# A change to a kernel

A Trainium2 kernel in raw Bass. Each change is traced through the code before it is run; then its result is given, and at the end why.

## The inputs

The reference program's inputs, by name, type and shape:

~~~text
L0_attn_x: float32 [8, 512, 256]
L0_attn_Wq: float32 [256, 1024]
L0_attn_Wk: float32 [256, 1024]
L0_attn_Wv: float32 [256, 1024]
L0_attn_W_pre_th: float32 [16, 16]
L0_attn_W_post_th: float32 [16, 16]
L0_attn_mem_k: float32 [16, 4, 64]
L0_attn_mem_v: float32 [16, 4, 64]
L0_attn_head_scale_params: float32 [1, 16, 1, 1]
L0_attn_Wg: float32 [256, 1024]
L0_attn_bg: float32 [1024]
L0_attn_Wo: float32 [1024, 256]
L0_ffn_cn_w1: float32 [256, 256]
L0_ffn_cn_b1: float32 [256]
L0_ffn_cn_w2: float32 [256, 128]
L0_ffn_cn_b2: float32 [128]
L0_ffn_cn_w3: float32 [128, 64]
L0_ffn_cn_b3: float32 [64]
L0_ffn_cn_w4: float32 [64, 1]
L0_ffn_cn_b4: float32 [1]
L0_ffn_gc_w1: float32 [256, 128]
L0_ffn_gc_b1: float32 [128]
L0_ffn_gc_w2: float32 [128, 64]
L0_ffn_gc_b2: float32 [64]
L0_ffn_gc_w3: float32 [64, 1]
L0_ffn_gc_b3: float32 [1]
L0_ffn_adaptive_range: float32 [1]
~~~

## The kernel

This version passes the check below. Parts that the changes do not touch are left out, as marked.

~~~python
import concourse.bass as bass
from concourse import mybir
import math
from contextlib import ExitStack
F32 = mybir.dt.float32
ALU = mybir.AluOpType
ACT = mybir.ActivationFunctionType
AX = mybir.AxisListType
B, N, D = 8, 512, 256
H, DH, MEM, TOPK = 16, 64, 4, 64
CYCLES = 3
P = 128
TPB = N // P
TILES = B * TPB
IG = 8
GPT = P // IG
GPB = N // IG
PAIRS = H // 2
HD = H * DH
J = N + MEM
HALF = P // 2
SBUFS = 8
EBUFS = 6
RBUFS = 4
# ... lines 25 to 33 stand in the diff
REDO_SBUFS = 6
REDO_LAG = 4
FMAX = float(3.4028234663852886e38)
LN_EPS = 1e-5
QK_SCALE = 10.0
I32 = mybir.dt.int32
# ... lines 40 to 46 stand in the diff
    lo, hi = -9.0, 9.0
    for _ in range(60):
        mid = (lo + hi) / 2
        lo, hi = (mid, hi) if 0.5 * (1 + math.erf(mid / math.sqrt(2))) < p else (lo, mid)
    return lo
def aim(g):
    seen = max(g * IG + MEM + (IG + 1) / 2, TARGET + 0.5)
    counted = g * IG + MEM
    z = max(normal_quantile(1 - TARGET / seen), -1.3)
    step = DAMP * math.sqrt(2 * math.pi) * math.exp(z * z / 2) / seen * max(seen / counted, 1.0)
    wanted = TARGET * min(counted / seen, 1.0)
    return z, step / 2, -z - step * (counted / 2 - wanted)
def tiles_of(dram, b):
    return dram[b * N:(b + 1) * N, :].rearrange("(t p) d -> p t d", p=P)
def ffn_phase(nc, tag, X, W, x_dram, out_dram, setup=None, ahead=(), reload=()):
    with ExitStack() as c:
        def sb(name, shape):
            return c.enter_context(nc.sbuf_tensor(f"{tag}_{name}", shape, F32))
        def sem(name):
            return c.enter_context(nc.semaphore(f"{tag}_{name}"))
        xn = [sb(f"xn{i}", [P, TPB, D]) for i in range(2)]
        stats = sb("stats", [P, 2, TPB, 6])
# ... lines 69 to 107 left out
        NU = CYCLES * B
# ... lines 109 to 111 left out
        uses = [("x", 0), ("x", 1)]
        for k in range(STEPS):
            if k < NU:
                uses.append(("w1", k))
            if k + 2 < B:
                uses.append(("x", k + 2))
            if 0 <= k - (NU - 2) < B:
                uses.append(("back", k - (NU - 2)))
        uses += [("back", b) for b in range(STEPS - NU + 2, B)]
        place = {u: i for i, u in enumerate(uses)}
        def wide(*u):
            return wide_bank[place[u] % 2]
        def wide_free(pe, *u):
# ... lines 125 to 127 left out
            what, j = uses[i]
# ... lines 129 to 135 left out
        def _(sp):
            if setup:
                setup.load_ffn(sp)
            else:
                for b in range(2):
                    sp.dma_start(X[:, b * TPB:(b + 1) * TPB, :], tiles_of(x_dram, b)).then_inc(x_loaded[part_of[b]], 16)
                for dst, src in reload:
                    sp.dma_start(dst, src).then_inc(weights_in, 16)
                for b in range(2, B):
                    sp.dma_start(X[:, b * TPB:(b + 1) * TPB, :], tiles_of(x_dram, b)).then_inc(x_loaded[part_of[b]], 16)
            if setup:
                setup.load_attention(sp)
            for dst, src in ahead:
                sp.dma_start(dst, src).then_inc(ahead_in, 16)
            for b in range(B):
                sp.wait_ge(x_added, b + 1)
                sp.dma_start(tiles_of(out_dram, b), X[:, b * TPB:(b + 1) * TPB, :]).then_inc(stored, 16)
# ... lines 153 to 156 left out
        def _(dve):
            done = [0]
            def step(ins):
# ... lines 160 to 162 left out
            def ln_stats(b):
# ... lines 164 to 173 left out
                nc.vector.tensor_scalar(mv[:, s, :, 1], mv[:, s, :, 1], LN_EPS, None, ALU.add).then_inc(stats_ready, 1)
# ... lines 175 to 187 left out
            def offsets(h):
                cols = slice(QUAD * h, QUAD * h + QUAD)
                dve.wait_ge(g_act, 3 * h + 3)
                nc.vector.tensor_scalar(offs[:, cols], gth[:, cols], W.sgn_ar07[:, 0:1], W.sgn01[:, 0:1], ALU.mult,
                                        ALU.add).then_inc(offs_ready, 1)
# ... lines 193 to 208 left out
            def add_back(b):
                dve.wait_ge(back_turned, b + 1)
                x = X[:, b * TPB:(b + 1) * TPB, :].rearrange("p t d -> p (t d)")
                nc.vector.scalar_tensor_tensor(out=x, in0=wide("back", b)[:, :, :].rearrange("p k n -> p (k n)"),
                                               scalar=0.5, in1=x, op0=ALU.mult, op1=ALU.add).then_inc(x_added, 1)
# ... lines 214 to 341 left out
        def _(act):
            def take_in(b):
                act.wait_ge(xn_turned, b + 1)
                for half in range(2):
                    nc.scalar.activation(ST[:, half, b, :], wide("x", b)[:, half, :], ACT.Identity,
                                         accum_out=xsum[:, half, b:b + 1]).then_inc(state_in, 1)
            def context(h, piece):
                cols = slice(QUAD * h, QUAD * h + QUAD)
                dst, rows, w_bias, scale, func = ((g1, P, W.gc_b1, 1.0 / N, ACT.Gelu), (g2, 64, W.gc_b2, 1.0, ACT.Gelu),
                                                  (gth, P, W.gc_b3h, 0.5, ACT.Tanh))[piece]
                act.wait_ge(g_mm, 3 * h + piece + 1)
                nc.scalar.activation(dst[0:rows, cols], bank2[0:rows, 0:QUAD], func, bias=w_bias[0:rows, 0:1],
                                     scale=scale).then_inc(g_act, 1)
            if setup:
                for b in range(B):
                    act.dma_start(X[:, b * TPB:(b + 1) * TPB, :], tiles_of(setup.x, b)).then_inc(x_loaded[part_of[b]], 16)
# ... lines 358 to 362 left out
            for k in range(STEPS):
# ... lines 364 to 367 left out
                if k < NU:
# ... lines 369 to 371 left out
                    for m in range(2):
                        act.wait_ge(w1_done, 2 * u + m + 1)
                        nc.scalar.activation(h1[u % 2][:, m, :], wide("w1", u)[:, m, :], ACT.Gelu,
                                             bias=W.cn_b1[:, m:m + 1]).then_inc(h1_ready, 1)
                if 0 <= k - 1 < NU:
# ... lines 377 to 380 left out
                    nc.scalar.activation(h2[u % 4][:, :], bank2[:, :], ACT.Gelu, bias=W.cn_b2[:, 0:1]).then_inc(h2_ready, 1)
                if 0 <= k - 2 < NU and k % 2:
# ... lines 383 to 386 left out
                    nc.scalar.activation(h3[pair % 2][:, :], bank3[:, :], ACT.Gelu, bias=W.cn_b3[:, 0:1]).then_inc(h3_ready, 1)
                if 0 <= k - 3 < NU and k % 2 == 0:
# ... lines 389 to 392 left out
                    nc.scalar.activation(tf[pair % 2][:, :, :], pair_out[:, :, :], ACT.Tanh, bias=W.cn_b4h[:, 0:1],
                                         scale=0.5).then_inc(tf_ready, 1)
# ... lines 395 to 400 left out
def place_weights(nc, ctx, W):
    def sb(name, shape):
        return ctx.enter_context(nc.sbuf_tensor(name, shape, F32))
    W.wide = {}
    W.cn_w3 = sb("cn_w3", [P, 64])
    W.cn_w4r = sb("cn_w4r", [P, P])
    W.cn_b1 = sb("cn_b1", [P, 2])
    W.cn_b2 = sb("cn_b2", [P, 1])
    W.cn_b3 = sb("cn_b3", [P, 1])
    W.cn_b4h = sb("cn_b4h", [P, 1])
    W.gc_w2 = sb("gc_w2", [P, 64])
    W.gc_w3r = sb("gc_w3r", [64, P])
    W.gc_b1 = sb("gc_b1", [P, 1])
    W.gc_b2 = sb("gc_b2", [64, 1])
    W.gc_b3h = sb("gc_b3h", [P, 1])
    W.sgn_ar07 = sb("sgn_ar07", [P, 1])
    W.sgn_ar03 = sb("sgn_ar03", [P, 1])
    W.sgn01 = sb("sgn01", [P, 1])
    W.ident = sb("ident", [P, P])
    W.neghalf = sb("neghalf", [P, 32])
    W.Wo = sb("Wo", [P, PAIRS, D])
    W.bgh = sb("bgh", [P, PAIRS])
    W.mixpre = sb("mixpre", [P, P])
    W.mixpost = sb("mixpost", [P, P])
    W.diagmask = sb("diagmask", [P, IG])
    W.half = sb("half", [P, 1])
    W.aim_first = sb("aim_first", [P, GPB])
    W.aim_slope = sb("aim_slope", [P, GPB])
    W.aim_base = sb("aim_base", [P, GPB])
    W.iotaM = sb("iotaM", [P, WINDOW])
    W.middle = sb("middle", [P, GPB])
    W.ones = sb("ones", [P, P])
    W.memkT = sb("memkT", [P, H, MEM])
def place_wide_weights(nc, ctx, W, tag, a):
    for name, shape in (("cn_w1", [P, 2, 256]), ("cn_w2", [P, 2, P]), ("gc_w1", [P, 2, P])):
        W.wide[name] = ctx.enter_context(nc.sbuf_tensor(f"{tag}_{name}", shape, F32))
    W.cn_w1, W.cn_w2, W.gc_w1 = (W.wide[n] for n in ("cn_w1", "cn_w2", "gc_w1"))
    return [(W.wide[n][:, :, :], a[n].rearrange("(k p) n -> p k n", p=P)) for n in ("cn_w1", "cn_w2", "gc_w1")]
class Setup:
    def __init__(self, nc, c, W, a, x1_dram):
        def tmp(name, shape):
            return c.enter_context(nc.sbuf_tensor(name, shape, F32))
        def sem(name):
            return c.enter_context(nc.semaphore(name))
        self.nc, self.W, self.x, self.x1_dram = nc, W, a["x"], x1_dram
# ... lines 446 to 458 left out
        self.row = tmp("row", [P, 1])
# ... lines 460 to 513 left out
    def load_ffn(self, sp):
        with self.nc.allow_non_contiguous_dma("small constants, once"):
            for dst, src in self.first:
                sp.dma_start(dst, src).then_inc(self.ffn_in, 16)
    def load_attention(self, sp):
        with self.nc.allow_non_contiguous_dma("small constants, once"):
            for dst, src in self.second:
                sp.dma_start(dst, src).then_inc(self.attn_in, 16)
# ... lines 522 to 525 left out
        nc, W = self.nc, self.W
# ... lines 527 to 538 left out
    def make_attention(self, pool):
        nc, W = self.nc, self.W
# ... lines 541 to 544 left out
        for i in range(GPB):
            nc.gpsimd.memset(W.middle[:, i:i + 1], group_width(i) / 2 - TARGET).then_inc(self.tables_made, 1)
# ... lines 547 to 556 left out
        nc, W, arc, sgn = self.nc, self.W, self.arc, self.sgn
# ... lines 558 to 570 left out
    def build_attention(self, dve):
        nc, W = self.nc, self.W
        wpre, wpost, hsc, mk, own, own2, row, rowi = (self.wpre, self.wpost, self.hsc, self.mk, self.own, self.own2,
# ... lines 574 to 619 left out
def group_width(n):
    return n % GPB * IG + IG + MEM
def attention_phase(nc, W, token_weights, a, x_dram, out_dram, again):
    with ExitStack() as c:
        def sb(name, shape, dtype=F32):
            return c.enter_context(nc.sbuf_tensor(name, shape, dtype))
        def sem(name):
            return c.enter_context(nc.semaphore(name))
        Wq, Wk, Wv, Wg = token_weights
        KT = sb("KT", [P, PAIRS, J])
# ... lines 630 to 642 left out
        SC = sb("SC", [P, IG, J])
        raw = [sb(f"raw{i}", [P, J]) for i in range(RAWS)]
        S = [sb(f"S{i}", [P, J]) for i in range(SBUFS)]
        near = [sb(f"near{i}", [P, J]) for i in range(2)]
        E = [sb(f"E{i}", [P, J]) for i in range(EBUFS)]
        junk_first = [sb(f"junk_first{i}", [P, J], mybir.dt.bfloat16) for i in range(2)]
        junk_side = [sb(f"junk_side{i}", [P, J], mybir.dt.bfloat16) for i in range(2)]
# ... lines 650 to 652 left out
        minus_thr = sb("minus_thr", [P, RING])
        below = sb("below", [P, RING])
# ... lines 655 to 660 left out
        rmax = sb("rmax", [P, RING])
# ... lines 662 to 670 left out
        def bank(name):
            return c.enter_context(nc.psum_tensor(name, [P, 512], F32))
        bankD = c.enter_context(nc.psum_tensor("bankD", [P, 2, 512], F32))
        bankB = [bank(f"bankB{i}") for i in range(2)]
        bankC = [bank(f"bankC{i}") for i in range(2)]
        bankM = bank("bankM")
        bankT = bank("bankT")
# ... lines 678 to 682 left out
        mixed = sem("mixed")
        S_out = sem("S_out")
        masked = sem("masked")
        below_done = sem("below_done")
        thr_moved = sem("thr_moved")
        thr_ready = sem("thr_ready")
        max_done = sem("max_done")
# ... lines 690 to 717 left out
        NT, NG, NU = TILES, TILES * GPT, 2 * TILES
        def half_width(u):
            return (u % (2 * TPB)) * HALF + HALF + MEM
        def wide(n):
            return min(group_width(n), 512)
        def is_wide(n):
            return group_width(n) > 512
        def score_steps(u, q):
            w = half_width(u)
            cuts = [(0, w)] if w <= 512 else [(0, w // 2), (w // 2, w)]
            return [("s", u, q, lo, hi) for lo, hi in cuts]
        def score_all(u):
            return [s for q in range(4) for s in score_steps(u, q)]
        def two(what, j):
            return [(what, j, 0), (what, j, 1)]
# ... lines 733 to 739 stand in the diff
            return None
        def early_values(t, g):
# ... lines 742 to 747 stand in the diff
            for g in range(0, GPT, 2):
# ... lines 749 to 772 stand in the diff
        place = {u: i for i, u in enumerate(uses)}
        assert len(place) == len(uses)
        before, last_use = {}, [0, 0]
        for i, u in enumerate(uses):
            banks = (0, 1) if u[0] == "s" else (u[2],)
            before[u] = max(last_use[d] for d in banks)
            for d in banks:
# ... lines 780 to 789 left out
        def is_ranked(n):
            return n % GPB >= FIRST_TOP
        def ranked_upto(n):
            if n < 0:
                return 0
            return n // GPB * (GPB - FIRST_TOP) + max(n % GPB + 1 - FIRST_TOP, 0)
        def ranked_in(n0):
            return [n for n in (n0, n0 + 1) if 0 <= n < NG and is_ranked(n)]
        def ring(ns):
            return slice(ns[0] % RING, ns[-1] % RING + 1)
        def col(n):
            return slice(n % RING, n % RING + 1)
# ... lines 802 to 805 left out
        def group(n):
            return slice(n % GPB, n % GPB + 1)
        @block.sync
        def _(sp):
            for t in range(XBUFS):
                sp.dma_start(xt[t][:, :], x_dram[t * P:(t + 1) * P, :]).then_inc(x_in[t], 16)
            for n in range(NG):
                u, g = divmod(n, IG)
                wait_read(sp, score_all(u)[-1])
                if n >= RAWS:
                    sp.wait_ge(mixed, n - RAWS + 1)
                w = group_width(n)
# ... lines 818 to 822 left out
                if t >= 0 and n % GPT == 6 and t + XBUFS < NT:
# ... lines 824 to 826 left out
            for t in range(NT - 3, NT):
                sp.wait_ge(x_added, t + 1)
                sp.dma_start(out_dram[t * P:(t + 1) * P, :], xt[t % XBUFS][:, :]).then_inc(x_out, 16)
            sp.wait_ge(x_out, 16 * NT)
        @block.tensor
        def _(pe):
# ... lines 833 to 839 left out
            def tokens(j, what, w, cols=slice(MEM, MEM + P), rows=P):
                wait_read(pe, ("xT", j, 0))
                if what in "vw":
                    pe.wait_ge(halo, j + 1)
                x = xnT[j % 2]
                for half in range(2):
                    def emit():
                        for k in range(2):
                            last = nc.tensor.matmul(bankD[0:rows, half, :], x[:, k, cols],
                                                    w[:, k, half * 512:half * 512 + 512], start=k == 0, stop=k == 1)
                        return last
                    pe_use(pe, (what, j, half), emit)
# ... lines 852 to 862 left out
            def turn_qk(j, i, what):
                pe.wait_ge(qk_ready, 2 * j + i + 1)
                for half in range(2):
                    def emit():
                        for q in range(4):
                            lo = (4 * half + q) * P
                            last = nc.tensor.transpose(bankD[:, half, q * P:(q + 1) * P], qk[:, i, lo:lo + P],
                                                       W.ident[:, :])
                        return last
                    pe_use(pe, (what, j, half), emit)
            def score(u, q):
                t, hh = divmod(u, 2)
                wait_read(pe, ("kT", t, 1))
                if u == 0:
                    pe.wait_ge(kmem, 2)
                for s in score_steps(u, q):
                    lo, hi = s[3:]
                    def emit():
                        for side_ in range(2):
                            for r in range(2):
                                rows, cols, pair = slice(64 * r, 64 * r + 64), slice(64 * side_, 64 * side_ + 64), 4 * side_ + q
                                last = nc.tensor.matmul(bankD[cols, r, 0:hi - lo],
                                                        QT[rows, pair, HALF * hh:HALF * hh + HALF], KT[rows, pair, lo:hi],
                                                        start=True, stop=True, skip_group_check=True)
                        return last
                    pe_use(pe, s, emit)
            def mix(n):
                pe.wait_ge(raw_in[n % RAWS], 16 * (n // RAWS + 1))
                if n >= 2:
                    pe.wait_ge(S_out, n - 1)
                last = nc.tensor.matmul(bankB[n % 2][:, 0:wide(n)], W.mixpre[:, :], raw[n % RAWS][:, 0:wide(n)],
                                        start=True, stop=True)
                if is_wide(n):
                    if n // GPT >= 2:
                        pe.wait_ge(x_added, n // GPT - 1)
                    last = nc.tensor.matmul(bankT[:, P:P + MEM], W.mixpre[:, :], raw[n % RAWS][:, 512:J],
                                            start=True, stop=True)
                last.then_inc(mixed, 1)
            def turn(n):
                t, g = divmod(n, GPT)
                pe.wait_ge(R_ready, n + 1)
                pe.wait_ge(E_zero, EBUFS * (n // GPB) + min(n % GPB, EBUFS - 1) + 1)
                if n >= 2:
                    pe.wait_ge(PT_out, n - 1)
                for jb in range(t % TPB + 1):
                    last = nc.tensor.matmul(bankC[n % 2][:, jb * P:(jb + 1) * P], E[n % EBUFS][:, jb * P:(jb + 1) * P],
                                            R[n % RBUFS][:, :], start=True, stop=True)
                if g == GPT - 1:
                    tail = (t % TPB + 1) * P
                    if t >= 2:
                        pe.wait_ge(x_added, t - 1)
                    last = nc.tensor.matmul(bankT[0:MEM, 0:P], E[n % EBUFS][:, tail:tail + MEM], R[n % RBUFS][:, :],
                                            start=True, stop=True)
                last.then_inc(turned, 1)
            def attend(u, pairs):
                t, hh = divmod(u, 2)
                if pairs[0] == 0:
# ... lines 920 to 923 left out
                    if hh:
                        wait_read(pe, ("w", t, 1) if t == NT - 1 else ("v", t + 1, 1))
# ... lines 926 to 944 left out
            def project(t):
# ... lines 946 to 948 left out
                pe.wait_ge(PT_out, min(GPT * (t + 2), NG))
                pe.wait_ge(S_out, min(GPT * (t + 2), NG))
                for q in range(PAIRS):
                    last = nc.tensor.matmul(bankT[:, D:2 * D], gate[t % GBUFS][:, q, :], W.Wo[:, q, :], start=q == 0,
                                            stop=q == PAIRS - 1)
                last.then_inc(projected, 1)
            xT(0)
            tokens(0, "q", Wq)
            tokens(0, "k", Wk)
            turn_qk(0, 0, "qT")
# ... lines 959 to 1005 stand in the diff
                        if what == "v":
                            tokens(j, "v", Wv, slice(0, P))
                        else:
                            tokens(j, "w", Wv, slice(P, P + MEM), MEM)
                if g == PROJECT_AT and 2 <= t < NT:
                    project(t - 2)
# ... lines 1012 to 1014 left out
            project(NT - 2)
            project(NT - 1)
            pe.wait_ge(flagged, B)
            nc.tensor.matmul(bankB[0][:, 0:B], W.ones[:, :], flag[:, :], start=True, stop=True).then_inc(flag_sum, 1)
        @block.scalar
        def _(act):
            def xT(j):
                if j >= 2:
                    wait_read(act, ("g", j - 2, 1))
                act_use(act, ("xT", j, 0), lambda: nc.scalar.copy(
                    xnT[j % 2][:, :, MEM:MEM + P], bankD[:, 0, 0:D].rearrange("p (k n) -> p k n", k=2)))
            def project_qk(j, i, what):
# ... lines 1027 to 1030 left out
                for half in range(2):
# ... lines 1032 to 1036 left out
                    act_use(act, (what, j, half), lambda: nc.scalar.copy(qk[:, i, cols], bankD[:, half, :]))
            def values(j, what, rows=P):
# ... lines 1039 to 1041 left out
                for half in range(2):
                    act_use(act, (what, j, half), lambda: nc.scalar.copy(
# ... lines 1044 to 1051 left out
            def gates(j):
                if j >= GBUFS:
                    act.wait_ge(projected, j - GBUFS + 1)
                for half in range(2):
                    def emit():
                        for q in range(4):
                            pair = 4 * half + q
                            last = nc.scalar.activation(gate[j % GBUFS][:, pair, :], bankD[:, half, q * P:(q + 1) * P],
                                                        ACT.Tanh, bias=W.bgh[:, pair:pair + 1], scale=0.5)
                        return last
                    act_use(act, ("g", j, half), emit)
            def qT(j):
                for half in range(2):
                    act_use(act, ("qT", j, half), lambda: nc.scalar.copy(
                        QT[:, 4 * half:4 * half + 4, :].rearrange("p q (u i g) -> p (q u) i g", u=2, i=IG),
                        bankD[:, half, :].rearrange("p (q g i) -> p q i g", q=8, i=IG)))
            def kT(j):
                t = j % TPB
                for half in range(2):
                    act_use(act, ("kT", j, half), lambda: nc.scalar.copy(
                        KT[:, 4 * half:4 * half + 4, MEM + t * P:MEM + (t + 1) * P],
                        bankD[:, half, :].rearrange("p (q n) -> p q n", q=4)))
            def score(u, q):
                if q == 0 and u:
                    for n in range(IG * u - RAWS, IG * u):
                        act.wait_ge(raw_in[n % RAWS], 16 * (n // RAWS + 1))
# ... lines 1078 to 1106 stand in the diff
                nc.scalar.activation(junk_side[n % 2][:, 0:w], S[n % SBUFS][:, 0:w], ACT.Sign,
                                     accum_out=signs[:, col(n)]).then_inc(signs_done, 1)
            def exp(n):
                act.wait_ge(nmax_ready, n + 1)
                if n >= EBUFS:
                    act.wait_ge(turned, n - EBUFS + 1)
                w = group_width(n)
                nc.scalar.activation(E[n % EBUFS][:, 0:w], S[n % SBUFS][:, 0:w], ACT.Exp, bias=nmax[:, col(n)]) \
                    .then_inc(exp_done, 1)
            def out_PT(n):
# ... lines 1117 to 1122 left out
                last = nc.scalar.copy(PT[u % 2][:, 0:blocks, :, at:at + IG],
                                      bankC[n % 2][:, 0:blocks * P].rearrange("p (j h i) -> p j h i", h=H, i=IG))
                if g == GPT - 1:
                    if t:
                        act.wait_ge(attended, 2 * t)
                    last = nc.scalar.copy(PTtail[:, :, :], bankT[0:MEM, 0:P].rearrange("p (h i) -> p h i", i=IG))
                last.then_inc(PT_out, 1)
            xT(0)
            project_qk(0, 0, "q")
            project_qk(0, 1, "k")
            qT(0)
            kT(0)
            for q in range(4):
                score(0, q)
# ... lines 1137 to 1165 stand in the diff
                if n0 >= LAG:
                    out_PT(n0 - LAG)
                    out_PT(n0 + 1 - LAG)
# ... lines 1169 to 1185 stand in the diff
                        values(j, what, P if what == "v" else MEM)
                    if g == 14 and t % TPB == 0:
                        memory_values(t)
            act.wait_ge(mem_in, 16 * B)
        @block.gpsimd
        def _(pool):
            def ln_rstd(j):
# ... lines 1193 to 1211 left out
            def mask(n):
                w = group_width(n)
                pool.wait_ge(S_out, n + 1)
                nc.gpsimd.tensor_tensor(S[n % SBUFS][:, w - IG:w], S[n % SBUFS][:, w - IG:w], W.diagmask[:, :],
                                        ALU.add).then_inc(masked, 1)
            def threshold(ns):
                cols, steps = ring(ns), in_batch(ns)
                pool.wait_ge(below_done, ranked_upto(ns[-1]))
                nc.gpsimd.tensor_tensor(moved[:, cols], below[:, cols], W.aim_slope[:, steps],
                                        ALU.mult).then_inc(thr_moved, len(ns))
                pool.wait_ge(thr_moved, ranked_upto(ns[-1]))
                nc.gpsimd.tensor_tensor(minus_thr[:, cols], moved[:, cols], W.aim_base[:, steps],
                                        ALU.add).then_inc(thr_ready, len(ns))
            def scaled_mix(n):
# ... lines 1226 to 1228 left out
                nc.gpsimd.tensor_scalar(R[n % RBUFS][:, :], W.mixpost[:, :], rinv[:, col(n)], 1.0, ALU.mult,
                                        ALU.mult).then_inc(R_ready, 1)
            ln_rstd(0)
            copy_halo(0)
            norm(0, 0)
            norm(0, 1)
            ln_rstd(1)
# ... lines 1236 to 1243 stand in the diff
                    nc.gpsimd.tensor_scalar(nmax[:, ring((m, m + 1))], rmax[:, ring((m, m + 1))], -1.0, 1.0, ALU.mult,
                                            ALU.mult).then_inc(nmax_ready, 2)
# ... lines 1246 to 1251 stand in the diff
                for m in (n0 - 2, n0 - 1):
                    if 0 <= m < NG and m % GPB < EBUFS:
                        if m >= EBUFS:
                            pool.wait_ge(turned, m - EBUFS + 1)
                        nc.gpsimd.memset(E[m % EBUFS][:, group_width(m):J], 0.0).then_inc(E_zero, 1)
                if live and ahead:
                    if g == 2:
# ... lines 1259 to 1263 left out
                if live and g == 8 and t + 2 < NT:
                    ln_rstd(t + 2)
        @block.vector
        def _(dve):
            done = [0]
            def step(ins):
# ... lines 1270 to 1272 left out
            def chain(ins):
                dve.wait_ge(tk, step(ins))
            def ln_stats(j):
# ... lines 1276 to 1280 left out
                nc.vector.tensor_scalar(mv[:, 1:2], mv[:, 1:2], LN_EPS, None, ALU.add).then_inc(xn_stats, 1)
# ... lines 1282 to 1287 left out
            def squares(j, i):
# ... lines 1289 to 1291 left out
                chain(nc.vector.reduce_sum(ssq[:, i, :], qksq[:, :].rearrange("p (h d) -> p h d", d=DH), axis=AX.X))
                nc.vector.tensor_scalar(ssq[:, i, :], ssq[:, i, :], 1e-24, None, ALU.max).then_inc(ssq_done, 1)
            def gate_half(u):
# ... lines 1295 to 1299 left out
                nc.vector.scalar_tensor_tensor(
                    out=gated_, in0=gated_, scalar=1.0,
                    in1=bankM[:, :].rearrange("p (q i) -> p q i", q=PAIRS), op0=ALU.add, op1=ALU.mult).then_inc(gated, 1)
            def residual(t):
                dve.wait_ge(projected, t + 1)
                x = xt[t % XBUFS][:, :]
                nc.vector.tensor_tensor(x, x, bankT[:, D:2 * D], ALU.add).then_inc(x_added, 1)
            def row_max(n):
# ... lines 1308 to 1314 stand in the diff
                at = {}
                if ranked:
                    cols = ring(ranked)
                    dve.wait_ge(signs_done, ranked_upto(ranked[-1]))
                    nc.vector.scalar_tensor_tensor(
                        out=side[:, cols], in0=signs[:, cols], scalar=0.5, in1=W.middle[:, in_batch(ranked)],
                        op0=ALU.mult, op1=ALU.add).then_inc(side_done, len(ranked))
                    dve.wait_ge(side_done, ranked_upto(ranked[-1]))
                    bits = side[:, cols].bitcast(I32)
                    flipped = step(nc.vector.tensor_scalar(flip[:, cols], bits, 31, 0x7FFFFFFF, ALU.arith_shift_right,
                                                           ALU.bitwise_or))
                    ordered = step(nc.vector.tensor_scalar(order[:, cols].bitcast(I32), bits, 0x7FFFFFFF, None,
                                                           ALU.bitwise_and))
                    dve.wait_ge(tk, flipped)
                    for n in ranked:
                        w = group_width(n)
                        at[n] = step(nc.vector.tensor_scalar(
                            near[n % 2][:, 0:w].bitcast(I32), S[n % SBUFS][:, 0:w].bitcast(I32), flip[:, col(n)], None,
                            ALU.bitwise_xor))
                    for n in ranked:
                        dve.wait_ge(tk, at[n])
                        at[n] = step(nc.vector.max(top[n % 2][:, 0:8], near[n % 2][:, 0:group_width(n)]))
                for r in range(1, WINDOW // 8):
                    for n in ranked:
                        row = near[n % 2][:, 0:group_width(n)]
                        dve.wait_ge(tk, at[n])
                        at[n] = step(nc.vector.match_replace(out=row, in_to_replace=top[n % 2][:, 8 * r - 8:8 * r],
                                                             in_values=row, imm_value=-FMAX))
                    for n in ranked:
                        dve.wait_ge(tk, at[n])
                        at[n] = step(nc.vector.max(top[n % 2][:, 8 * r:8 * r + 8], near[n % 2][:, 0:group_width(n)]))
                if ranked:
                    for n in ranked:
                        dve.wait_ge(tk, max(at[n], ordered))
                        nc.vector.scalar_tensor_tensor(
                            out=picked[n % 2][:, :], in0=W.iotaM[:, :], scalar=order[:, col(n)], in1=top[n % 2][:, :],
                            op0=ALU.is_equal, op1=ALU.mult,
                            accum_out=key[:, parity(n), n % GPB:n % GPB + 1]).then_inc(picked_done, 1)
                    dve.wait_ge(picked_done, ranked_upto(ranked[-1]))
                    limited = step(nc.vector.tensor_tensor(
                        limit[:, cols].bitcast(I32), key[:, parity(n0), in_batch(ranked)].bitcast(I32), flip[:, cols],
                        ALU.bitwise_xor))
                for n in both:
                    w = group_width(n)
# ... lines 1359 to 1362 left out
                    if n in ranked:
                        dve.wait_ge(tk, limited)
                        least = limit[:, col(n)]
                    at[n] = step(nc.vector.scalar_tensor_tensor(
                        out=E[n % EBUFS][:, 0:w], in0=S[n % SBUFS][:, 0:w], scalar=least, in1=E[n % EBUFS][:, 0:w],
                        op0=ALU.is_ge, op1=ALU.mult, accum_out=rsum[:, col(n)]))
                dve.wait_ge(tk, at[n0 + 1])
                nc.vector.reciprocal(rinv[:, ring(both)], rsum[:, ring(both)]).then_inc(E_ready, 2)
            def mark_batch(i):
                kept = key[:, i % 2, FIRST_TOP:GPB]
                chain(nc.vector.tensor_scalar(found[:, FIRST_TOP:GPB], kept, 0.0, None, ALU.is_gt, ALU.add,
                                              accum_out=worst[:, 0:1]))
# ... lines 1375 to 1390 left out
            for n0 in range(0, NG, 2):
                t, g = divmod(n0, GPT)
                if 2 <= n0 and n0 + 2 < NG:
                    row_max(n0 + 2)
                    row_max(n0 + 3)
                if g == 2 and t + 2 < NT:
                    ln_stats(t + 2)
                select_pair(n0)
                if g == 6 and t + 2 < NT:
                    ln_apply(t + 2)
                if g % 8 == 2 and t:
                    gate_half(2 * t - 2 + g // 8)
                if g == 14 and t + 2 < NT:
# ... lines 1404 to 1410 stand in the diff
            gate_half(NU - 2)
            gate_half(NU - 1)
            residual(NT - 2)
            residual(NT - 1)
            dve.wait_ge(flag_sum, 1)
            nc.vector.tensor_scalar(again[:, :], bankB[0][:, 0:B], P - 0.5, None, ALU.is_lt).then_inc(tk, 1)
def redo_phase(nc, W, token_weights, a, x_dram, out_dram, again):
    with ExitStack() as c:
        def sb(name, shape):
            return c.enter_context(nc.sbuf_tensor(f"redo_{name}", shape, F32))
        Wq, Wk, Wv, Wg = token_weights
        KT = sb("KT", [P, PAIRS, J])
# ... lines 1423 to 1435 left out
        raw = [sb(f"raw{i}", [P, J]) for i in range(2)]
        S = [sb(f"S{i}", [P, J]) for i in range(REDO_SBUFS)]
        work = [sb(f"work{i}", [P, J]) for i in range(2)]
        top = [sb(f"top{i}", [P, TOPK]) for i in range(2)]
        nmax = sb("nmax", [P, 8])
        E = [sb(f"E{i}", [P, J]) for i in range(4)]
        rmax = sb("rmax", [P, 8])
# ... lines 1443 to 1447 left out
        def bank(name):
            return c.enter_context(nc.psum_tensor(f"redo_{name}", [P, 512], F32))
        bankA = bank("bankA")
        bankB = [bank(f"bankB{i}") for i in range(2)]
# ... lines 1452 to 1455 left out
        assert group_width(LASTG) - 512 == MEM and group_width(LASTG - 1) <= 512
# ... lines 1457 to 1462 left out
        row = sb("row", [P, 1])
# ... lines 1464 to 1466 left out
        def body(mode, b):
            first = mode == "first"
            with ExitStack() as cs:
# ... lines 1470 to 1475 left out
                mixed = sem("mixed")
                S_out = sem("S_out")
                masked = sem("masked")
# ... lines 1479 to 1506 left out
                NT = 1 if first else TPB
                NG = NT * GPT
                D_uses = []
                for T in range(NT):
# ... lines 1511 to 1543 left out
                def wait_read(eng, j, *steps):
                    for step in steps:
                        eng.wait_ge(D_read[D_bank(j, step)], D_index(j, step)[1] + 1)
# ... lines 1547 to 1552 left out
                def dve_ln_stats(dve, j):
# ... lines 1554 to 1560 left out
                    nc.vector.tensor_scalar(mv[:, 1:2], mv[:, 1:2], LN_EPS, None, ALU.add).then_inc(xn_stats, 1)
# ... lines 1562 to 1567 left out
                def dve_ssq(dve, j, i):
# ... lines 1569 to 1571 left out
                    chain(dve, nc.vector.reduce_sum(ssq[:, i, :], qksq[:, :].rearrange("p (h d) -> p h d", d=DH),
                                                    axis=AX.X))
# ... lines 1574 to 1618 left out
                def pe_gates(pe, j):
                    x = xnT[tpar(j)]
                    for half in range(2):
                        def emit(d):
                            for q in range(4):
                                for k in range(2):
                                    col = (4 * half + q) * P
# ... lines 1626 to 1629 left out
                def pe_turn(pe, j, i, what):
                    pe.wait_ge(qk_ready, 2 * full(j) + i + 1)
                    for half in range(2):
                        def emit(d):
                            for q in range(4):
                                col = (2 * q + half) * P
# ... lines 1636 to 1734 left out
                def wide(n):
                    return min(group_width(n), 512)
                def is_wide(n):
                    return group_width(n) > 512
# ... lines 1739 to 1759 left out
                def pe_mix(pe, n):
                    pe.wait_ge(raw_out, n + 1)
                    if n >= 2:
                        pe.wait_ge(S_out, n - 1)
# ... lines 1764 to 1768 left out
                    last.then_inc(mixed, 1)
                def pe_turn_group(pe, n):
# ... lines 1771 to 1778 left out
                    if g == GPT - 1:
                        if is_wide(n):
                            pe.wait_ge(S_out, n + 1)
# ... lines 1782 to 1859 left out
                def act_raw(act, n):
                    act.wait_ge(scored, n + 1)
                    if n >= 2:
                        act.wait_ge(mixed, n - 1)
# ... lines 1864 to 1867 left out
                def act_S(act, n):
                    act.wait_ge(mixed, n + 1)
# ... lines 1870 to 1874 left out
                    last.then_inc(S_out, 1)
                def act_exp(act, n):
# ... lines 1877 to 1880 left out
                    nc.scalar.activation(E[n % 4][:, 0:w], S[n % REDO_SBUFS][:, 0:w], ACT.Exp,
                                         bias=nmax[:, n % 8:n % 8 + 1]).then_inc(exp_done, 1)
# ... lines 1883 to 1936 left out
                def _(pool):
                    for n0 in range(0, NG + REDO_LAG, 2):
# ... lines 1939 to 1958 left out
                        for n in both:
                            pool.wait_ge(S_out, n + 1)
                            w = group_width(n)
                            nc.gpsimd.tensor_tensor(S[n % REDO_SBUFS][:, w - IG:w], S[n % REDO_SBUFS][:, w - IG:w],
                                                    diagmask[:, :], ALU.add).then_inc(masked, 1)
# ... lines 1964 to 1981 left out
                def _(sp):
# ... lines 1983 to 1994 left out
                    sp.wait_ge(x_out, 16 * NT)
                @block.vector
                def _(dve):
# ... lines 1998 to 2007 left out
                    def residual(t):
                        dve.wait_ge(projected, t + 1)
                        x = xt[t % TPB][:, :]
                        nc.vector.tensor_tensor(x, x, bankM[:, 0:D], ALU.add).then_inc(x_added, 1)
                    def step(ins, n, dep):
# ... lines 2013 to 2015 left out
                    def top_pair(n0):
# ... lines 2017 to 2019 left out
                        for n in both:
                            dve.wait_ge(masked, n + 1)
                            if n >= 8:
                                dve.wait_ge(nmax_ready, n - 7)
                            nc.vector.reduce_max(rmax[:, n % 8:n % 8 + 1], S[n % REDO_SBUFS][:, 0:group_width(n)],
                                                 axis=AX.X).then_inc(top_first, 1)
                        rounds = TOPK // 8
                        for r in range(rounds):
                            for n in ranked:
                                src = work[n % 2] if r else S[n % REDO_SBUFS]
# ... lines 2030 to 2032 left out
                            if r < rounds - 1:
                                for n in ranked:
                                    src = work[n % 2] if r else S[n % REDO_SBUFS]
# ... lines 2036 to 2140 left out
def build(nc, a, out):
# ... lines 2142 to 2144 left out
    with ExitStack() as ctx:
        W = Weights()
        place_weights(nc, ctx, W)
        names = ("Wq", "Wk", "Wv", "Wg")
        token_weights = [ctx.enter_context(nc.sbuf_tensor(n, [P, 2, HD], F32)) for n in names]
        with nc.sbuf_tensor("X_first", [P, TILES, D], F32) as X, ExitStack() as own:
# ... lines 2151 to 2157 left out
        with nc.sbuf_tensor("X_last", [P, TILES, D], F32) as X, ExitStack() as own:
# ... lines 2159 to 2183 left out
~~~

## The check

Each version is built for the chip and then run in the instruction-level simulator with its race detector on. The run must end, and the outputs must be finite and agree with the reference within bounds. A version can fail by a data race, a semaphore race, a deadlock, NaN or inf, wrong values, a read of memory that it has not written, or a refusal by the build. The simulator fills memory that was never written with NaN and refuses most reads of bytes that still belong to an earlier tile.

## Change 1, to the kernel above

~~~diff
--- before.py
+++ after.py
@@ -25,9 +25,9 @@
 XBUFS = 6
 GBUFS = 3
 PROJECT_AT = 8
-GATES_AT = 12
+GATES_AT = (6, 6, 6, 6)
 V0_AT = 4
-V1_AT = 6
+V1_AT = 2
 LAG = 6
 RAWS = 6
 RING = 16
@@ -40,7 +40,6 @@
 WINDOW = 16
 TARGET = TOPK - 0.5
 DAMP = 0.775
-NUDGE = 1.0 + 2.0 ** -23
 MASKED = -FMAX / 2
 FIRST_TOP = TOPK // IG - 1
 def normal_quantile(p):
@@ -733,7 +732,7 @@
         def values_at(t, g):
             if g == V1_AT and t % TPB == 1:
                 return ("v", t)
-            if g == 14 and t % TPB in (1, 2):
+            if g == 14 and t % TPB in ((1, 2) if V1_AT else (0, 1, 2)):
                 return ("v", t + 1)
             if g == 14 and t == NT - 1:
                 return ("w", t)
@@ -742,6 +741,8 @@
             return t % TPB == 0 and g == V0_AT
         def slot(j):
             return j % (TPB + 1)
+        def gates_turn(t):
+            return GATES_AT[t % TPB]
         uses = [("xT", 0, 0)] + two("q", 0) + two("k", 0) + two("qT", 0) + two("kT", 0) + score_all(0)
         for t in range(NT):
             ahead = t + 1 < NT
@@ -749,24 +750,24 @@
                 if g == 0 and ahead:
                     uses += [("xT", t + 1, 0)] + two("q", t + 1)
                 if g == 2:
-                    uses += score_steps(2 * t + 1, 0)
-                if g == 2 and ahead:
-                    uses += two("k", t + 1)
+                    uses += score_steps(2 * t + 1, 0) + score_steps(2 * t + 1, 1)
                 if g == 4:
-                    uses += score_steps(2 * t + 1, 1) + score_steps(2 * t + 1, 2)
+                    uses += score_steps(2 * t + 1, 2)
                 if early_values(t, g):
                     uses += two("v", t)
-                if g == 4:
+                if g == 4 and ahead:
+                    uses += two("k", t + 1)
+                if g == 6:
                     uses += score_steps(2 * t + 1, 3)
-                if g == 6 and ahead:
-                    uses += two("qT", t + 1)
                 if g == 8 and ahead:
-                    uses += two("kT", t + 1) + score_steps(2 * t + 2, 0)
+                    uses += two("qT", t + 1) + two("kT", t + 1)
                 if g == 10 and ahead:
+                    uses += score_steps(2 * t + 2, 0)
+                if g == 12 and ahead:
                     uses += score_steps(2 * t + 2, 1) + score_steps(2 * t + 2, 2)
-                if g == 12 and ahead:
+                if g == 14 and ahead:
                     uses += score_steps(2 * t + 2, 3)
-                if g == GATES_AT:
+                if g == gates_turn(t):
                     uses += two("g", t)
                 if values_at(t, g):
                     uses += two(*values_at(t, g))
@@ -959,47 +960,46 @@
             turn_qk(0, 1, "kT")
             for q in range(4):
                 score(0, q)
-            mix(0)
-            mix(1)
             for n0 in range(0, NG + LAG, 2):
                 t, g = divmod(n0, GPT)
                 live, ahead = n0 < NG, t + 1 < NT
                 if live:
+                    mix(n0)
                     if g == 0 and ahead:
                         xT(t + 1)
                     if g == 2:
                         score(2 * t + 1, 0)
                     if g == 4:
-                        score(2 * t + 1, 1)
                         score(2 * t + 1, 2)
                     if early_values(t, g):
                         tokens(t, "v", Wv, slice(0, P))
+                    if g == 6:
+                        score(2 * t + 1, 3)
+                    if g == 8 and ahead:
+                        turn_qk(t + 1, 0, "qT")
+                    if g == 12 and ahead:
+                        score(2 * t + 2, 1)
+                    if g == 14 and ahead:
+                        score(2 * t + 2, 3)
+                    mix(n0 + 1)
+                if n0 >= LAG:
+                    turn(n0 - LAG)
+                if n0 >= LAG:
+                    turn(n0 + 1 - LAG)
+                if live:
+                    if g == 0 and ahead:
+                        tokens(t + 1, "q", Wq)
+                    if g == 2:
+                        score(2 * t + 1, 1)
+                    if g == 4 and ahead:
+                        tokens(t + 1, "k", Wk)
                     if g == 8 and ahead:
                         turn_qk(t + 1, 1, "kT")
                     if g == 10 and ahead:
-                        score(2 * t + 2, 1)
+                        score(2 * t + 2, 0)
                     if g == 12 and ahead:
-                        score(2 * t + 2, 3)
-                if n0 >= LAG:
-                    turn(n0 - LAG)
-                    turn(n0 + 1 - LAG)
-                if n0 + 2 < NG:
-                    mix(n0 + 2)
-                    mix(n0 + 3)
-                if live:
-                    if g == 0 and ahead:
-                        tokens(t + 1, "q", Wq)
-                    if g == 2 and ahead:
-                        tokens(t + 1, "k", Wk)
-                    if g == 4:
-                        score(2 * t + 1, 3)
-                    if g == 6 and ahead:
-                        turn_qk(t + 1, 0, "qT")
-                    if g == 8 and ahead:
-                        score(2 * t + 2, 0)
-                    if g == 10 and ahead:
                         score(2 * t + 2, 2)
-                    if g == GATES_AT:
+                    if g == gates_turn(t):
                         gates(t)
                     if values_at(t, g):
                         what, j = values_at(t, g)
@@ -1078,29 +1078,22 @@
                 for s in score_steps(u, q):
                     lo, hi = s[3:]
                     act_use(act, s, lambda: nc.scalar.copy(SC[:, 2 * q:2 * q + 2, lo:hi], bankD[:, :, 0:hi - lo]))
-            def count_below(n):
-                act.wait_ge(mixed, n + 1)
-                if ranked_upto(n - 2):
-                    act.wait_ge(below_done, ranked_upto(n - 2))
-                w = group_width(n) - IG
-                nc.scalar.activation(junk_first[n % 2][:, 0:w], bankB[n % 2][:, 0:w], ACT.Sign, scale=-1.0,
-                                     bias=W.aim_first[:, group(n)], accum_out=below[:, col(n)]).then_inc(below_done, 1)
             def evict(n):
                 act.wait_ge(mixed, n + 1)
                 if n >= SBUFS:
                     act.wait_ge(E_ready, n - SBUFS + 1)
-                src = bankB[n % 2][:, 0:wide(n)]
-                if is_ranked(n):
-                    act.wait_ge(thr_ready, ranked_upto(n))
-                    if is_wide(n):
-                        nc.scalar.activation(S[n % SBUFS][:, 512:J], bankT[:, P:P + MEM], ACT.Identity, scale=NUDGE,
-                                             bias=minus_thr[:, col(n)])
-                    nc.scalar.activation(S[n % SBUFS][:, 0:wide(n)], src, ACT.Identity, scale=NUDGE,
-                                         bias=minus_thr[:, col(n)]).then_inc(S_out, 1)
-                else:
-                    nc.scalar.copy(S[n % SBUFS][:, 0:wide(n)], src).then_inc(S_out, 1)
+                if is_wide(n):
+                    nc.scalar.copy(S[n % SBUFS][:, 512:J], bankT[:, P:P + MEM])
+                nc.scalar.copy(S[n % SBUFS][:, 0:wide(n)], bankB[n % 2][:, 0:wide(n)]).then_inc(S_out, 1)
+            def count_below(n):
+                act.wait_ge(S_out, n + 1)
+                if ranked_upto(n - 2):
+                    act.wait_ge(below_done, ranked_upto(n - 2))
+                w = group_width(n) - IG
+                nc.scalar.activation(junk_first[n % 2][:, 0:w], S[n % SBUFS][:, 0:w], ACT.Sign, scale=-1.0,
+                                     bias=W.aim_first[:, group(n)], accum_out=below[:, col(n)]).then_inc(below_done, 1)
             def count_sides(n):
-                act.wait_ge(masked, n + 1)
+                act.wait_ge(max_done, n + 1)
                 if ranked_upto(n - 2):
                     act.wait_ge(signs_done, ranked_upto(n - 2))
                 w = group_width(n)
@@ -1137,29 +1130,29 @@
             for n0 in range(0, NG + LAG, 2):
                 t, g = divmod(n0, GPT)
                 live, ahead = n0 < NG, t + 1 < NT
-                for n in ranked_in(n0):
-                    count_below(n)
                 if live:
+                    evict(n0)
                     if g == 0 and ahead:
                         xT(t + 1)
                     if g == 2:
                         score(2 * t + 1, 0)
                     if g == 4:
-                        score(2 * t + 1, 1)
                         score(2 * t + 1, 2)
                     if early_values(t, g):
                         values(t, "v")
+                    if g == 6:
+                        score(2 * t + 1, 3)
                     if g == 8 and ahead:
-                        kT(t + 1)
-                    if g == 10 and ahead:
+                        qT(t + 1)
+                    if g == 12 and ahead:
                         score(2 * t + 2, 1)
-                    if g == 12 and ahead:
+                    if g == 14 and ahead:
                         score(2 * t + 2, 3)
+                    evict(n0 + 1)
+                for n in ranked_in(n0):
+                    count_below(n)
                 for n in ranked_in(n0 - 2):
                     count_sides(n)
-                if live:
-                    evict(n0)
-                    evict(n0 + 1)
                 for n in (n0 - 2, n0 - 1):
                     if 0 <= n < NG:
                         exp(n)
@@ -1169,17 +1162,17 @@
                 if live:
                     if g == 0 and ahead:
                         project_qk(t + 1, 0, "q")
-                    if g == 2 and ahead:
+                    if g == 2:
+                        score(2 * t + 1, 1)
+                    if g == 4 and ahead:
                         project_qk(t + 1, 1, "k")
-                    if g == 4:
-                        score(2 * t + 1, 3)
-                    if g == 6 and ahead:
-                        qT(t + 1)
                     if g == 8 and ahead:
+                        kT(t + 1)
+                    if g == 10 and ahead:
                         score(2 * t + 2, 0)
-                    if g == 10 and ahead:
+                    if g == 12 and ahead:
                         score(2 * t + 2, 2)
-                    if g == GATES_AT:
+                    if g == gates_turn(t):
                         gates(t)
                     if values_at(t, g):
                         what, j = values_at(t, g)
@@ -1236,8 +1229,6 @@
             for n0 in range(0, NG + LAG, 2):
                 t, g = divmod(n0, GPT)
                 live, ahead = n0 < NG, t + 1 < NT
-                if ranked_in(n0):
-                    threshold(ranked_in(n0))
                 if 0 <= n0 - 2 < NG:
                     m = n0 - 2
                     pool.wait_ge(max_done, m + 2)
@@ -1246,6 +1237,8 @@
                 if live:
                     mask(n0)
                     mask(n0 + 1)
+                if ranked_in(n0):
+                    threshold(ranked_in(n0))
                 for n in (n0 - 4, n0 - 3):
                     if 0 <= n < NG:
                         scaled_mix(n)
@@ -1308,7 +1301,13 @@
                 dve.wait_ge(masked, n + 1)
                 if n >= RING:
                     dve.wait_ge(nmax_ready, n - RING + 1)
-                nc.vector.reduce_max(rmax[:, col(n)], S[n % SBUFS][:, 0:group_width(n)], axis=AX.X).then_inc(max_done, 1)
+                row = S[n % SBUFS][:, 0:group_width(n)]
+                if is_ranked(n):
+                    dve.wait_ge(thr_ready, ranked_upto(n))
+                    nc.vector.tensor_scalar(row, row, minus_thr[:, col(n)], None, ALU.add, ALU.max,
+                                            accum_out=rmax[:, col(n)]).then_inc(max_done, 1)
+                else:
+                    nc.vector.reduce_max(rmax[:, col(n)], row, axis=AX.X).then_inc(max_done, 1)
             def select_pair(n0):
                 both = (n0, n0 + 1)
                 ranked = ranked_in(n0)
@@ -1404,7 +1403,7 @@
                     squares(t + 2, 0)
                 if g == 6 and t >= 2:
                     residual(t - 2)
-                if g == 0 and t and t + 1 < NT:
+                if g == 2 and t and t + 1 < NT:
                     squares(t + 1, 1)
                 if (n0 + 2) % GPB == 0:
                     mark_batch(n0 // GPB)
~~~

### Trace

1. The hunks, in diff order.
 - Constants: `GATES_AT` becomes a tuple, `V1_AT` 6→2, `NUDGE` goes.
 - `values_at`: `(1, 2) if V1_AT else ...`; new `gates_turn`.
 - `uses`: new order of bankD uses for scores, k, qT, kT, gates.
 - PE loop: `mix(n0)`, `mix(n0+1)` run in their own iteration, no lookahead; bankB, bankT, bankD.
 - ACT: `evict` is a plain copy into S; `count_below` reads S, not bankB; `count_sides` waits `max_done`.
 - ACT loop: evicts interleaved with scores, counts after.
 - Pool: `threshold` after the masks; minus_thr, thr_ready.
 - DVE `row_max`: in-place add of minus_thr with max accumulator, S and rmax.
 - DVE: `squares(t + 1, 1)` from g 0 to g 2.

2. Do bankD's three orders agree?
 - `uses`: g0 xT, q; g2 s0, s1 (then v when t%4==1); g4 s2, early v, k; g6 s3, gates; g8 qT, kT; g10 next s0; g12 s1, s2; g14 s3, then v or w.
 - PE: g2 `score(2t+1, 0)`, then `score(2t+1, 1)` and values in the tail; g4 score 2, early v, k; g6 score 3 before `mix(n0 + 1)`, gates in the tail; g8 qT, kT; g12 1 then 2; g14 3 then values.
 - ACT has the same list. For the last tile the `ahead` guards match in all three. The orders agree.

3. Is a value or a gate taken too early?
 - `GATES_AT[t % TPB]` is 6 for all four tiles. ACT `gates(t)` waits `projected, j - GBUFS + 1` = t-2. PE runs `project(t - 3)` in tile t-1 at g 8, ahead of tile t's g 6, so the count is reachable without anything later. That same wait protects gate[t%3].
 - With `V1_AT` = 2, `values_at` gives v(t) at g 2 when t%4==1, and the conditional still yields (1, 2). At t=5 the slot is 0, last used by tile 0, whose batch's attends end at n0=76; v(5) comes at n0=82. The value copy's own waits and the placing of `copy_halo` are left out, but a g-14 v(t+1) already needs its halo within tile t, so a halo for tile t by tile t-1 is consistent.

4. SC, KT and QT reuse.
 - ACT `score(u, 0)` waits `raw_in` for the six groups before 8u. At t=0, g2, u=1: group 7's DMA needs `mixed` 2, met by mix(0), mix(1) of n0=0. At g10, u=2: group 15 needs `mixed` 10, met by mix(9) at n0=8. Had this score stayed in g8's first part it would need later mixes; at g10 it does not.
 - Group 8's raw DMA needs the last score of u=1, read at n0=6, and mix(8) is at n0=8; group 16's needs g14, and mix(16) is at n0=16.
 - qT and kT overwrite QT and KT at g8, behind score(2t+1,3) at g6 on both PE and ACT. Closed.

5. PSUM of the mixes. `mix(n)` waits `S_out, n - 1`, so the evict of n-2 has finished with bankB[n%2]. `count_below` no longer reads bankB, so S_out is now the last reader's signal. The wide mix n=16t+15 (t%4==3) waits `x_added` t-1, that is residual(t-2), and its S_out wait covers ACT's older PTtail copy; `project` waits S_out for all groups of older tiles. No two engines meet in bankT through this change.

6. S: does the new in-place write by DVE race with ACT or Pool?
 - `evict(n)` writes S, S_out. `count_below` waits `S_out, n + 1` and reads columns 0:w-8; `mask` writes w-8:w. Disjoint; for n%64=63, 0:508 against 508:516.
 - DVE waits `masked, n + 1` and, when ranked, `thr_ready, ranked_upto(n)`. Pool raises thr_ready after `below_done`, raised by count_below itself. So DVE writes after both.
 - The pair (6, 7) has one ranked group (FIRST_TOP = 7): Pool adds `len(ns)` = 1 and DVE needs 1; the pair (8, 9) makes 3. Counts agree.
 - `count_sides` waits `max_done, n + 1`, so it reads shifted values. DVE's later reads of S follow `signs_done`, hence its own write's completion; no bare same-engine read-after-write is left.
 - S[n%8] is rewritten after E_ready n-7, behind every reader.

7. Rings. minus_thr col n%16 was last read by row_max(n-16); Pool has waited `max_done` ≥ n0 earlier in that iteration. For below, evict's E_ready on n-8 lies behind row_max(n-16), which waited on thr_ready of n-16. rmax keeps its nmax_ready wait. Closed.

8. Is the new DVE operation legal and right? Row and scalar are fp32 in SBUF, one `[P, 1]` pointer scalar, exact overlap of input and output. The form "scalar2 None, second op as the reduction, accum_out" is that of `mark_batch`, there with add. A max start value of 0 would still only shift a softmax bias. VectorE computes in fp32, so x+minus_thr replaces x·NUDGE+minus_thr; near the threshold the difference is exact. An exact zero now gives Sign 0 and a half-integer `order`, which matches no `iotaM` entry if that holds integers (its fill is left out); key would stay 0 and the batch is flagged for redo through `found`. Rare and apparently covered. MASKED is -FMAX/2, so adding a threshold does not overflow.

9. Cycle among ACT, Pool, DVE? DVE iteration n0 needs thr_ready for n0+2, n0+3 before `select_pair(n0)`. That needs ACT iteration n0+2's evicts (E_ready n0-4 at most) and counts, and Pool iteration n0+2, which starts on max_done n0+2, from DVE iteration n0-2. Pool's preceding scaled_mix(n0-2, n0-1) needs select_pair(n0-2). PE mix(n0+3) needs its `raw_in`, S_out of n0+1 and, when wide, `x_added` of an older tile. ACT's `count_sides(n0, n0+1)` comes after its count_below. Every edge points back. The old order, threshold before masks, would also have served.

10. `squares(t+1,1)` at DVE g2 needs ACT's k at iteration 16t+4. That needs exp(16t+3), Pool's nmax of iteration 16t+4, and turn(16t-1), from select_pair(16t-2). All precede the squares. Pool's norm of k must sit at g4 or later; those lines are left out. The k turn at g8 allows it, and one step after q's would place it there. For t=0 squares(1,1) is in the left-out prologue; ACT reaches k(1) at n0=4 after exp(2), exp(3), so row_max(2) and row_max(3) must come before it. Not shown, so a residual risk only.

11. Residual at g6 waits project(t-2) at PE n0=16t+8. PE there needs turn(16t+3), from select_pair(16t+2), and qT, kT, whose norms come earlier by the same reading. DVE has already done row_max(16t+9). No cycle.

12. No fault is met in the printed lines. The riskiest new access is DVE's in-place shift of S beside ACT's count and Pool's mask; `dve.wait_ge(thr_ready, ranked_upto(n))`, with the masked wait above it, closes it. What remains is a possible hang in the unseen prologue or norm placement, and the max accumulator. The forecast is a pass.

Verdict before the run: it passes the check (chance of passing: 80 in 100).

### Result

The version produced NaN or inf.

~~~text
NonfiniteError: near1 has 1 nan elements, 0.0019337871287128713%
~~~

## Trying a fix

`near1` has one NaN. The printed share is 1 in 51712, or 128 rows of 404 columns, so the group has `n % GPB` = 49. `near` holds the bits of S XORed with `flip`, which is 0x7FFFFFFF or 0xFFFFFFFF. A shifted score of exactly +0.0 becomes one of those patterns, both NaN. Step 8 met the zero but followed it only through Sign, `order`, `iotaM`, `key` and `found`. Formerly ACT computed x·NUDGE+minus_thr with one rounding, which kept x equal to the threshold off zero. The new `ALU.add` yields 0.0 there. DVE rounds after each operation, so restoring NUDGE there would not help. A repair can make zero nonzero before `count_sides` and `near` read S, keeping other values. Adding 2^-100 after the difference, before `max_done`, does so. The redo phase has no such shift.

~~~diff
--- before.py
+++ after.py
@@ -41,4 +41,5 @@
 TARGET = TOPK - 0.5
 DAMP = 0.775
+OFF_ZERO = 2.0 ** -100
 MASKED = -FMAX / 2
 FIRST_TOP = TOPK // IG - 1
@@ -1305,6 +1306,7 @@
                 if is_ranked(n):
                     dve.wait_ge(thr_ready, ranked_upto(n))
-                    nc.vector.tensor_scalar(row, row, minus_thr[:, col(n)], None, ALU.add, ALU.max,
-                                            accum_out=rmax[:, col(n)]).then_inc(max_done, 1)
+                    chain(nc.vector.tensor_scalar(row, row, minus_thr[:, col(n)], None, ALU.add, ALU.max,
+                                                  accum_out=rmax[:, col(n)]))
+                    nc.vector.tensor_scalar(row, row, OFF_ZERO, None, ALU.add).then_inc(max_done, 1)
                 else:
                     nc.vector.reduce_max(rmax[:, col(n)], row, axis=AX.X).then_inc(max_done, 1)
~~~

A zero becomes 2^-100, whose exponent field 27 turns into 228 under the XOR, so `near` is finite and Sign gives +1. Ordinary differences absorb the addend unchanged. `chain` orders the second in-place write behind the first, and `max_done` still rises once per group, after both. New risk is small: one more `tk` count, kept by `step`, and one more pass. A pass is likely, though the NaN may have hidden a wrong maximum or a later race in the reordered loops. Chance of passing: 85 in 100.

The patched version passed the check.

The run confirms that the NaN is gone and that the reordered loops hold in the simulator; the patched version was not run on a chip. The patch cures the fault at ordinary score magnitudes: only a difference of exactly -2^-100 would still cancel. It keeps the fused shift and maximum, but each ranked group gets a second in-place pass over its row, and `count_sides` waits for that pass too. For the zero that reaches `near`, the printed code shows no other place to mend. The body of `step`, which keeps the `tk` count that `chain` waits on, is left out, so for that count the passing run is the evidence.

## Why change 1 failed

The Trainium skill (ScalarE) states that the affine is one fused multiply-add with a single rounding. x(1 + 2^-23) needs more than 24 bits unless x is zero or a power of two, so before the change it practically never cancelled an fp32 bias.

The Trainium skill (DVE raw-bit mode) has XOR exact on the 32-bit lane, so a chip would form the same pattern; the harm there was not measured.

The trace in hindsight. Step 8 went wrong. It met the right event, "An exact zero now gives Sign 0 and a half-integer `order`", but followed it only through `order`, `iotaM`, `key` and `found` and closed it as "Rare and apparently covered". Its detail was false too: `group_width` is even and `TARGET` is 63.5, so `order` is ordinarily a half-integer, and a single Sign 0 makes it whole.

The line with `0x7FFFFFFF, ALU.arith_shift_right, ALU.bitwise_or` and the `ALU.bitwise_xor` that writes `near` are both printed, and they come before `order` is used in `picked`. A redo flag raised later cannot help against a value refused there.

Step 8 also treated dropping `NUDGE` as neutral because "the difference is exact"; without the nudge that exact difference is zero whenever the score equals the threshold. Step 1 recorded "`NUDGE` goes" and no step asked what 1.0 + 2.0 ** -23 was for.

Step 12's "No fault is met in the printed lines" was therefore false: the lines that form the NaN are printed. It then named a hang and the max accumulator as what remained. The patched version passed with the accumulator and the order of the loops left as the change made them. Two side remarks were also wrong, without bearing on the result: in step 4, `score(2 * t + 2, 0)` had stood in the tail of g 8, not in its first part; in step 9, the `scaled_mix` that precedes the threshold of Pool iteration n0+2 is that of n0-4 and n0-3, since `scaled_mix` of n0-2 and n0-1 follows it.

To carry over. When a change drops an odd constant from arithmetic whose result is later reinterpreted as bits, work out which value the constant kept from occurring, and push exact zero through every bitwise step that follows.
